# Selective-scan stage: two-chunk lookahead for the projections, and final state sum and output add deferred into the next chunk

A Trainium2 kernel in raw Bass, reviewed for correctness before it was run.

## The reference

~~~python
import numpy as np
import jax
import jax.numpy as jnp
def _softmax(x, axis=-1):
    return jax.nn.softmax(x, axis=axis)
def _gelu(x):
    return jax.nn.gelu(x, approximate=True)
def _silu(x):
    return jax.nn.silu(x)
def _sigmoid(x):
    return jax.nn.sigmoid(x)
def _layernorm(x, axis=-1, eps=1e-5):
    m = jnp.mean(x, axis=axis, keepdims=True)
    v = jnp.var(x, axis=axis, keepdims=True)
    return (x - m) / jnp.sqrt(v + eps)
def _scatter_add(tgt, idx, src, axis=0):
    return tgt.at[idx].add(src)
def _segment_sum(src, seg, n):
    return jax.ops.segment_sum(src, seg, n)
kernel_name = 'mk_conv_seq_d2_conv_nchw192_914bc8'
def setup_inputs(seed: int = 0):
    np.random.seed(seed)
    _w = jnp.asarray
    def _rec_inputs():
        import jax
        import jax.numpy as jnp
        _gk = jax.random.key(seed)
        x = -0.0001538 + 1 * jax.random.normal(jax.random.fold_in(_gk, 1), (8, 192, 64, 64), jnp.float32)
        return x
    x = _rec_inputs()
    def _L0_conv_setup():
        import jax, jax.numpy as jnp
        import numpy as np
        B, C, H, W = (8, 192, 64, 64)
        D_INNER = 192
        N_STATE = 4
        DT_RANK = 12
        K_DIRS = 4
        def _ln_cf(x, w, b, eps=1e-05):
            mu = x.mean(1, keepdims=True)
            var = ((x - mu) ** 2).mean(1, keepdims=True)
            return (x - mu) / jnp.sqrt(var + eps) * w[None, :, None, None] + b[None, :, None, None]
        def _selective_scan(u, dt, A, Bv, Cv):
            def step(h, inp):
                dt_t, u_t, B_t, C_t = inp
                dA = jnp.exp(dt_t[..., None] * A)
                h = dA * h + dt_t[..., None] * B_t[:, :, None, :] * u_t[..., None]
                y = jnp.einsum('bkdn,bkn->bkd', h, C_t)
                return (h, y)
            h0 = jnp.zeros(u.shape[:3] + (A.shape[-1],), u.dtype)
            xs = (jnp.moveaxis(dt, -1, 0), jnp.moveaxis(u, -1, 0), jnp.moveaxis(Bv, -1, 0), jnp.moveaxis(Cv, -1, 0))
            _, ys = jax.lax.scan(step, h0, xs)
            return jnp.moveaxis(ys, 0, -1)
        key = jax.random.key(seed)
        ks = jax.random.split(key, 8)
        s = 0.02
        return {'x': jax.random.normal(ks[0], (B, C, H, W), jnp.float32), 'ln_w': jnp.ones((C,), jnp.float32), 'ln_b': jnp.zeros((C,), jnp.float32), 'in_proj_w': jax.random.normal(ks[1], (2 * D_INNER, C), jnp.float32) * s, 'conv_w': jax.random.normal(ks[2], (D_INNER, 1, 3, 3), jnp.float32) * s, 'conv_b': jnp.zeros((D_INNER,), jnp.float32), 'x_proj_w': jax.random.normal(ks[3], (K_DIRS, DT_RANK + 2 * N_STATE, D_INNER), jnp.float32) * s, 'dt_proj_w': jax.random.normal(ks[4], (K_DIRS, D_INNER, DT_RANK), jnp.float32) * s, 'dt_proj_b': jnp.full((K_DIRS, D_INNER), -4.6, jnp.float32), 'A_log': jnp.log(jnp.broadcast_to(jnp.arange(1, N_STATE + 1, dtype=jnp.float32), (K_DIRS, D_INNER, N_STATE))), 'Ds': jnp.ones((K_DIRS, D_INNER), jnp.float32), 'out_norm_w': jnp.ones((D_INNER,), jnp.float32), 'out_norm_b': jnp.zeros((D_INNER,), jnp.float32), 'out_proj_w': jax.random.normal(ks[5], (C, D_INNER), jnp.float32) * s}
    _L0_conv_all = _L0_conv_setup()
    _L0_conv_in = {k: v for k, v in _L0_conv_all.items() if k in ('ln_w', 'ln_b', 'in_proj_w', 'conv_w', 'conv_b', 'x_proj_w', 'dt_proj_w', 'dt_proj_b', 'A_log', 'Ds', 'out_norm_w', 'out_norm_b', 'out_proj_w', )}
    del _L0_conv_all
    def _L1_conv_setup():
        import jax, jax.numpy as jnp
        import numpy as np
        def _conv1x1(x, w, b):
            return jnp.einsum('oc,bchw->bohw', w, x) + b[None, :, None, None]
        key = jax.random.key(seed)
        ks = jax.random.split(key, 9)
        B, C, O, H, W = (8, 192, 96, 64, 64)
        s_in = 1.0 / np.sqrt(C)
        s_out = 1.0 / np.sqrt(O)
        return {'x': jax.random.normal(ks[0], (B, C, H, W), dtype=jnp.float32), 'g_w': jax.random.normal(ks[1], (O, C), dtype=jnp.float32) * s_in, 'g_b': jax.random.normal(ks[2], (O,), dtype=jnp.float32) * s_in, 'theta_w': jax.random.normal(ks[3], (O, C), dtype=jnp.float32) * s_in, 'theta_b': jax.random.normal(ks[4], (O,), dtype=jnp.float32) * s_in, 'phi_w': jax.random.normal(ks[5], (O, C), dtype=jnp.float32) * s_in, 'phi_b': jax.random.normal(ks[6], (O,), dtype=jnp.float32) * s_in, 'W_w': jax.random.normal(ks[7], (C, O), dtype=jnp.float32) * s_out, 'W_b': jax.random.normal(ks[8], (C,), dtype=jnp.float32) * s_out}
    _L1_conv_all = _L1_conv_setup()
    _L1_conv_in = {k: v for k, v in _L1_conv_all.items() if k in ('g_w', 'g_b', 'theta_w', 'theta_b', 'phi_w', 'phi_b', 'W_w', 'W_b', )}
    del _L1_conv_all
    return {
        "x": x,
        "L0_conv_ln_w": _L0_conv_in["ln_w"],
        "L0_conv_ln_b": _L0_conv_in["ln_b"],
        "L0_conv_in_proj_w": _L0_conv_in["in_proj_w"],
        "L0_conv_conv_w": _L0_conv_in["conv_w"],
        "L0_conv_conv_b": _L0_conv_in["conv_b"],
        "L0_conv_x_proj_w": _L0_conv_in["x_proj_w"],
        "L0_conv_dt_proj_w": _L0_conv_in["dt_proj_w"],
        "L0_conv_dt_proj_b": _L0_conv_in["dt_proj_b"],
        "L0_conv_A_log": _L0_conv_in["A_log"],
        "L0_conv_Ds": _L0_conv_in["Ds"],
        "L0_conv_out_norm_w": _L0_conv_in["out_norm_w"],
        "L0_conv_out_norm_b": _L0_conv_in["out_norm_b"],
        "L0_conv_out_proj_w": _L0_conv_in["out_proj_w"],
        "L1_conv_g_w": _L1_conv_in["g_w"],
        "L1_conv_g_b": _L1_conv_in["g_b"],
        "L1_conv_theta_w": _L1_conv_in["theta_w"],
        "L1_conv_theta_b": _L1_conv_in["theta_b"],
        "L1_conv_phi_w": _L1_conv_in["phi_w"],
        "L1_conv_phi_b": _L1_conv_in["phi_b"],
        "L1_conv_W_w": _L1_conv_in["W_w"],
        "L1_conv_W_b": _L1_conv_in["W_b"],
    }
def reference(x, L0_conv_ln_w, L0_conv_ln_b, L0_conv_in_proj_w, L0_conv_conv_w, L0_conv_conv_b, L0_conv_x_proj_w, L0_conv_dt_proj_w, L0_conv_dt_proj_b, L0_conv_A_log, L0_conv_Ds, L0_conv_out_norm_w, L0_conv_out_norm_b, L0_conv_out_proj_w, L1_conv_g_w, L1_conv_g_b, L1_conv_theta_w, L1_conv_theta_b, L1_conv_phi_w, L1_conv_phi_b, L1_conv_W_w, L1_conv_W_b):
    import jax
    import jax.numpy as jnp
    def _L0_conv_ref(x, ln_w, ln_b, in_proj_w, conv_w, conv_b, x_proj_w, dt_proj_w, dt_proj_b, A_log, Ds, out_norm_w, out_norm_b, out_proj_w):
        import jax, jax.numpy as jnp
        import numpy as np
        B, C, H, W = (8, 192, 64, 64)
        D_INNER = 192
        N_STATE = 4
        DT_RANK = 12
        K_DIRS = 4
        def _ln_cf(x, w, b, eps=1e-05):
            mu = x.mean(1, keepdims=True)
            var = ((x - mu) ** 2).mean(1, keepdims=True)
            return (x - mu) / jnp.sqrt(var + eps) * w[None, :, None, None] + b[None, :, None, None]
        def _selective_scan(u, dt, A, Bv, Cv):
            def step(h, inp):
                dt_t, u_t, B_t, C_t = inp
                dA = jnp.exp(dt_t[..., None] * A)
                h = dA * h + dt_t[..., None] * B_t[:, :, None, :] * u_t[..., None]
                y = jnp.einsum('bkdn,bkn->bkd', h, C_t)
                return (h, y)
            h0 = jnp.zeros(u.shape[:3] + (A.shape[-1],), u.dtype)
            xs = (jnp.moveaxis(dt, -1, 0), jnp.moveaxis(u, -1, 0), jnp.moveaxis(Bv, -1, 0), jnp.moveaxis(Cv, -1, 0))
            _, ys = jax.lax.scan(step, h0, xs)
            return jnp.moveaxis(ys, 0, -1)
        R = dt_proj_w.shape[-1]
        N = A_log.shape[-1]
        xn = _ln_cf(x, ln_w, ln_b)
        xz = jnp.einsum('dc,bchw->bdhw', in_proj_w, xn)
        xc, z = jnp.split(xz, 2, axis=1)
        xc = jax.lax.conv_general_dilated(xc, conv_w, (1, 1), 'SAME', feature_group_count=xc.shape[1])
        xc = jax.nn.silu(xc + conv_b[None, :, None, None])
        Bsz, D, Hh, Ww = xc.shape
        L = Hh * Ww
        x_hw = xc.reshape(Bsz, D, L)
        x_wh = xc.transpose(0, 1, 3, 2).reshape(Bsz, D, L)
        xs = jnp.stack([x_hw, x_wh, x_hw[..., ::-1], x_wh[..., ::-1]], axis=1)
        x_dbl = jnp.einsum('kcd,bkdl->bkcl', x_proj_w, xs)
        dts, Bv, Cv = jnp.split(x_dbl, [R, R + N], axis=2)
        dt = jnp.einsum('kdr,bkrl->bkdl', dt_proj_w, dts) + dt_proj_b[None, :, :, None]
        dt = jax.nn.softplus(dt)
        A = -jnp.exp(A_log)
        ys = _selective_scan(xs, dt, A, Bv, Cv) + Ds[None, :, :, None] * xs
        y = ys[:, 0] + ys[:, 2, :, ::-1] + ys[:, 1].reshape(Bsz, D, Ww, Hh).transpose(0, 1, 3, 2).reshape(Bsz, D, L) + ys[:, 3, :, ::-1].reshape(Bsz, D, Ww, Hh).transpose(0, 1, 3, 2).reshape(Bsz, D, L)
        y = y.reshape(Bsz, D, Hh, Ww)
        y = _ln_cf(y, out_norm_w, out_norm_b)
        y = y * jax.nn.silu(z)
        out = jnp.einsum('cd,bdhw->bchw', out_proj_w, y)
        return x + out
    def _L1_conv_ref(x, g_w, g_b, theta_w, theta_b, phi_w, phi_b, W_w, W_b):
        import jax, jax.numpy as jnp
        import numpy as np
        def _conv1x1(x, w, b):
            return jnp.einsum('oc,bchw->bohw', w, x) + b[None, :, None, None]
        B, C, H, W = x.shape
        O = g_w.shape[0]
        N = H * W
        g_x = _conv1x1(x, g_w, g_b).reshape(B, O, N)
        theta_x = _conv1x1(x, theta_w, theta_b).reshape(B, O, N)
        phi_x = _conv1x1(x, phi_w, phi_b).reshape(B, O, N)
        f1 = jnp.einsum('bon,bom->bnm', theta_x, phi_x)
        f_div_C = jax.nn.softmax(f1, axis=-1)
        y = jnp.einsum('bnm,bom->bon', f_div_C, g_x)
        y = y.reshape(B, O, H, W)
        W_y = _conv1x1(y, W_w, W_b)
        return W_y + x
    def _gn(v, G=32, eps=1e-5):
        B_, C_, H_, W_ = v.shape
        g = v.reshape(B_, G, C_ // G, H_, W_)
        m = jnp.mean(g, axis=(2, 3, 4), keepdims=True)
        s = jnp.var(g, axis=(2, 3, 4), keepdims=True)
        return ((g - m) / jnp.sqrt(s + eps)).reshape(v.shape)
    def _ln_c(v, eps=1e-6):
        m = jnp.mean(v, axis=1, keepdims=True)
        s = jnp.var(v, axis=1, keepdims=True)
        return (v - m) / jnp.sqrt(s + eps)
    def _ln_t(v, eps=1e-5):
        m = jnp.mean(v, axis=-1, keepdims=True)
        s = jnp.var(v, axis=-1, keepdims=True)
        return (v - m) / jnp.sqrt(s + eps)
    def _to_tokens(v):
        B_, C_, H_, W_ = v.shape
        return v.reshape(B_, C_, H_ * W_).transpose(0, 2, 1)
    def _from_tokens(t, like):
        B_, C_, H_, W_ = like.shape
        return t.transpose(0, 2, 1).reshape(B_, C_, H_, W_)
    x = _L0_conv_ref(x, L0_conv_ln_w, L0_conv_ln_b, L0_conv_in_proj_w, L0_conv_conv_w, L0_conv_conv_b, L0_conv_x_proj_w, L0_conv_dt_proj_w, L0_conv_dt_proj_b, L0_conv_A_log, L0_conv_Ds, L0_conv_out_norm_w, L0_conv_out_norm_b, L0_conv_out_proj_w)
    x = _L1_conv_ref(x, L1_conv_g_w, L1_conv_g_b, L1_conv_theta_w, L1_conv_theta_b, L1_conv_phi_w, L1_conv_phi_b, L1_conv_W_w, L1_conv_W_b)
    return x
_drawn_inputs = setup_inputs
def setup_inputs(seed=0):
    import zlib
    import numpy as np
    out = dict(_drawn_inputs(seed))
    spreads = {'L0_conv_ln_w': (1.0, 0.557),
     'L0_conv_ln_b': (0.0, 0.734),
     'L0_conv_conv_b': (0.0, 0.1),
     'L0_conv_dt_proj_b': (-4.599999904632568, 0.6),
     'L0_conv_Ds': (1.0, 0.6),
     'L0_conv_out_norm_w': (1.0, 0.6),
     'L0_conv_out_norm_b': (0.0, 0.588)}
    factors = {'L0_conv_x_proj_w': 64.0,
     'L0_conv_dt_proj_w': 64.0,
     'L0_conv_A_log': 64.0,
     'L1_conv_phi_b': 64.0}
    for name, (base, spread) in spreads.items():
        noise = np.random.default_rng([zlib.crc32(name.encode()), seed]).standard_normal(out[name].shape)
        drawn = base * np.exp(spread * noise) if base else spread * noise
        out[name] = jnp.asarray(drawn.astype(out[name].dtype))
    for name, factor in factors.items():
        out[name] = (out[name] * factor).astype(out[name].dtype)
    return out
~~~

## The kernel before

This version passed the check below.

Parts that the change does not touch are left out, as marked.

~~~python
from contextlib import ExitStack
import numpy as np
import concourse.bass as bass
from concourse import mybir
F32 = mybir.dt.float32
F32R = mybir.dt.float32r
ALU = mybir.AluOpType
ACT = mybir.ActivationFunctionType
AX = mybir.AxisListType
B, C, HH, WW = 8, 192, 64, 64
L = HH * WW
P = 128
R = C - P
NS, RANK, K = 4, 12, 4
O = 96
T = 512
NCH = L // T
RPC = T // WW
NX = RANK + 2 * NS
NT = NS + NS // 2
NP = NT // 2
LO = 32
PW = WW + 2
G = K * NCH
MT = L // P
MP = MT // 2
ALOG_MAX = 85.0
V_LNW, V_LNB, V_CB, V_DS, V_ONW, V_ONB, V_WB = 0, 2, 4, 6, 14, 16, 18
V_A, V_TAP, V_TB, V_PB, NV = 20, 44, 62, 63, 64
def build(nc, nb, x, vec, w_in, w_x, w_dt, sel, fold, ident, w_out, w_att, gb, w_w, out):
# ... lines 31 to 33 left out
    with ctx:
        def sb(name, shape, dt=F32, where=ctx):
            return where.enter_context(nc.sbuf_tensor(name, shape, dt))
        def sem(name):
            return ctx.enter_context(nc.semaphore(name))
# ... lines 39 to 69 left out
        Y = [pad0, pad1]
# ... lines 71 to 120 left out
        dA = sb("dA", [P, 2, 2, T], where=scx)
        bs = sb("bs", [P, 2, 2, T], where=scx)
        dbu = sb("dbu", [P, 2, 2, T], where=scx)
        h = sb("h", [P, 2, NT, T], where=scx)
        hc = sb("hc", [P, 2, T], where=scx)
        scx.close()
        ps = ctx.enter_context(nc.psum_tensor("ps", [P, 8, T], F32))
# ... lines 128 to 130 left out
        stages = 4
        def barrier(eng, b, n):
            eng.sem_inc(mark, 1)
            eng.drain().then_inc(stage_done, 1)
            eng.wait_ge(stage_done, b * (5 * stages) + (5 * (n + 1) + 5))
            eng.sem_inc(mark, 1)
        S = {n: sem(n) for n in (
            "consts_set", "borders_set", "scan_set", "att_set", "thc_set",
# ... lines 139 to 141 left out
            "xdbl_ready", "xd_ready", "xhi_ready", "xlo_ready", "dtpre_ready", "soft_ready", "res_ready", "sp_ready",
            "dt_ready", "du_ready", "dA_ready", "bbc_ready", "bs_ready", "cbc_ready", "dbu_ready", "scan_link",
            "hc_ready", "summed", "y_added", "zero_h",
            "yt_ready", "mix_link", "gated_ready", "mixed", "x1_ready", "phi_ready", "phf_ready", "phh_ready", "phl_ready",
            "gt_ready", "gth_ready", "gtl_ready",
            "theta_ready", "thf_ready", "thh_ready", "thl_ready", "top_ready", "top_read", "nmx_ready", "shift_ready",
            "thc_ready", "st_ready", "pf_ready", "ph_ready", "pl_ready", "pv_ready", "yraw_ready", "rden_ready",
            "rb_ready", "yn_ready", "wy_ready", "fin_ready", "out_stored")}
        block = ctx.enter_context(nc.Block())
        LOADS = [(vecs[:, :], vec), (win0[:, :], w_in[0:P]), (win1[:, :], w_in[P:C]), (wx0[:, :], w_x[0:P]), (wx1[:, :], w_x[P:2 * P]),
                 (wdt[:, :], w_dt), (foldw[:, :], fold), (eye[:, :], ident), (wo0[:, :], w_out[0:P]), (wo1[:, :], w_out[P:C]),
                 (wa0[:, :], w_att[0:P]), (wa1[:, :], w_att[P:C]), (gbr[:, :], gb), (ww[:, :], w_w), (gate[0:64, 0, 0:12 * P], sel)]
        NL = 16 * len(LOADS)
        def run_chunks(eng, b, body):
            def place(k, n):
                return n if k < 2 else NCH - 1 - n
            for k in range(K):
                with eng.Fori(0, NCH // 2 - 1) as cc:
                    for e in range(2):
                        n = cc * 2 + e
                        body(k, place(k, n), e, b * G + n + k * NCH, k, place(k, n + 1), False)
                for n in (NCH - 2, NCH - 1):
                    nk, nn = (k, n + 1) if n + 1 < NCH else (k + 1, 0)
                    body(k, place(k, n), n % 2, b * G + (k * NCH + n), nk, place(nk, nn), nk == K)
        def run_project(eng, step):
            step(-1, 1, "n")
            step(0, 0, "np")
            step(1, 1, "np")
            step(2, 0, "npc")
            with eng.Fori(0, (NCH - 4) // 2) as cc:
                for e in range(2):
                    step(cc * 2 + (3 + e), (3 + e) % 2, "npcu")
            step(NCH - 1, 1, "pcu")
            step(NCH, 0, "cu")
            step(NCH + 1, 1, "cu")
            step(NCH + 2, 0, "u")
        def run_mix(eng, step):
            step(-1, 1, "n")
            step(0, 0, "np")
            with eng.Fori(0, (NCH - 4) // 2) as cc:
                for e in range(2):
                    step(cc * 2 + (1 + e), (1 + e) % 2, "np")
            step(NCH - 3, 1, "np")
            step(NCH - 2, 0, "np")
            step(NCH - 1, 1, "p")
        def run_attend(eng, attend):
            attend(0, 0, False, True)
            with eng.Fori(0, (NCH - 2) // 2) as cc:
                for e in range(2):
                    attend(cc * 2 + (1 + e), (1 + e) % 2, True, True)
            attend(NCH - 1, 1, True, False)
        TOPS = [0] + [1] * 10 + [2] * 3 + [0] * 2
        FIRST_TOP = [sum(TOPS[:m]) for m in range(MP)]
        assert sum(TOPS) == MP
        LAG = 2
        RB_AT, WY_AT, WR_AT = 4, 7, 9
        @block.sync
        def _(sp):
# ... lines 200 to 202 left out
            barrier(sp, 0, -1)
            with sp.Fori(0, nb) as b:
                def loads(n):
                    with sp.Fori(0, NCH // 2) as cc:
                        for q in range(2):
                            i = (b * 2 + n) * NCH + cc * 2 + q
                            sp.wait_ge(S["x_free"], i + 1)
                            sl = bass.ds((cc * 2 + q) * T, T)
                            sp.dma_start(xa[:, q, :], xr[b, 0:P, sl]).then_inc(S[f"x_loaded{q}"], 16)
                            sp.dma_start(xb[:, q, :], xr[b, P:C, sl]).then_inc(S[f"x_loaded{q}"], 16)
# ... lines 213 to 216 left out
                barrier(sp, b, 2)
                with sp.Fori(0, NCH) as c:
                    sp.wait_ge(S["fin_ready"], (b * NCH + c) * 2 + 4)
                    sl = bass.ds(c * T, T)
# ... lines 221 to 225 left out
        def _(pe):
            mm = pe.matmul
            barrier(pe, 0, -1)
            def mean_of(bank, a, r, s):
                mm(ps[:, bank, :], avg[:, :], a, start=True, stop=False)
                mm(ps[:, bank, :], avg[0:R, :], r, start=False, stop=True).then_inc(S[s], 1)
            with pe.Fori(0, nb) as b:
                def two(bank, part):
                    w0 = slice(part * P, part * P + P)
                    mm(ps[:, bank, :], win0[:, w0], na[:, :], start=True, stop=False)
                    return mm(ps[:, bank, :], win1[:, w0], nb_[:, :], start=False, stop=True)
                def step(c, par, which):
                    i, j = b * NCH + c, b * NCH + (c + 1)
# ... lines 239 to 256 left out
                barrier(pe, b, 0)
                def xdbl(k, c, g):
                    pe.wait_ge(S["xlo_ready"], g + 1)
                    order = k % 2
                    mm(flat(ps[0:64, 0, :]), wx0[:, k * 64:k * 64 + 64], chunk(u[:, 0], c, order), start=True, stop=False,
                       skip_group_check=True)
                    mm(flat(ps[0:64, 0, :]), wx1[:, k * 64:k * 64 + 64], chunk(u[:, 1], c, order), start=False,
                       stop=True, skip_group_check=True).then_inc(S["xdbl_ready"], 1)
                def dtproj(k, g):
                    pe.wait_ge(S["xd_ready"], g + 1)
                    pe.wait_ge(S["dt_ready"], g + 1)
# ... lines 268 to 271 left out
                def spread(what, q, par):
                    base = 0 if what == "B" else NT
                    bank = 2 if what == "B" else 4
                    for e in range(2):
                        j = base + 2 * q + e
                        m = mm(ps[:, bank + e, :], selr[:, j * P:(j + 1) * P], xhl[par][:, :], start=True, stop=True)
                    m.then_inc(S["bbc_ready" if what == "B" else "cbc_ready"], 1)
                def sumstates(q, g, s):
                    pe.wait_ge(S["hc_ready"], s + 2)
                    if q == 0:
                        pe.wait_ge(S["y_added"], g + 1)
                    for e in range(2):
                        if q < 2:
                            m = mm(ps[:, 1, :], eye[:, :], hc[:, e, :], start=(q == 0 and e == 0),
                                   stop=(q == 1 and e == 1))
                        else:
                            m = mm(ps[R:P, 0, :], foldw[:, :], hc[:, e, :], start=(e == 0), stop=(e == 1),
                                   skip_group_check=True)
                    m.then_inc(S["summed"], 1)
                def body(k, c, par, g, nk, ncx, last):
                    for q in range(NP):
                        s = g * NP + q
                        if q == 0 and not last:
                            xdbl(nk, ncx, g + 1)
                        if not (last and q == NP - 1):
                            if q == NP - 1:
                                pe.wait_ge(S["xlo_ready"], g + 3)
                            pe.wait_ge(S["bs_ready"], s + 2)
                            spread("B", (q + 1) % NP, par if q < NP - 1 else 1 - par)
                        pe.wait_ge(S["hc_ready"], s + 2)
                        spread("C", q, par)
                        if q > 0:
                            sumstates(q - 1, g, s)
                        if q == 0 and not last:
                            dtproj(nk, g + 1)
                    sumstates(NP - 1, g, g * NP + NP)
                g_0 = b * G
                xdbl(0, 0, g_0)
                dtproj(0, g_0)
                pe.wait_ge(S["xlo_ready"], g_0 + 2)
                spread("B", 0, 0)
                run_chunks(pe, b, body)
                barrier(pe, b, 1)
                def step(c, par, which):
                    i, j = b * NCH + c, b * NCH + (c + 1)
                    n = (b * 2 + 1) * NCH + (c + 1)
                    q = 1 - par
                    if "n" in which:
                        pe.wait_ge(S["yt_ready"], j + 1)
                        mean_of(0, pad0[:, bass.ds((c + 1) * T, T)], yt[:, q, :], "mean_ready")
                    if "p" in which:
                        pe.wait_ge(S["gated_ready"], i * 2 + 4)
                        for bank, lo, hi in ((2, 0, P), (3, P, C)):
                            mm(ps[0:hi - lo, bank, :], wo0[:, lo:hi], oa[:, :], start=True, stop=False)
                            m = mm(ps[0:hi - lo, bank, :], wo1[:, lo:hi], ob[:, :], start=False, stop=True)
                        m.then_inc(S["mixed"], 1)
                    if "n" in which:
                        pe.wait_ge(S["sq_ready"], n * 2 + 2)
                        mean_of(1, sqa[:, :], sqb[:, :], "var_ready")
                    if "p" in which:
                        pe.wait_ge(S["x1_ready"], i * 2 + 2)
                        pe.wait_ge(S["phl_ready"], i + 1)
                        mm(ps[0:O, 4, :], wa0[:, O:2 * O], na[:, :], start=True, stop=False)
                        mm(ps[0:O, 4, :], wa1[:, O:2 * O], nb_[:, :], start=False, stop=True)\
                            .then_inc(S["phi_ready"], 1)
                        pe.wait_ge(S["gtl_ready"], i + 1)
                        for t in range(T // P):
                            dst = ps[:, 5, t * P:t * P + O]
                            mm(dst, na[:, t * P:(t + 1) * P], wa0[:, 2 * O:3 * O], start=True, stop=False)
                            mm(dst, nb_[:, t * P:(t + 1) * P], wa1[:, 2 * O:3 * O], start=False, stop=False)
                            m = mm(dst, ones[0:1, :], gbr[:, :], start=False, stop=True)
                        m.then_inc(S["gt_ready"], 1)
                run_mix(pe, step)
                barrier(pe, b, 2)
                def theta(c, i, before):
                    if before:
                        pe.wait_ge(S["fin_ready"], i * 2 - 2)
                    mm(ps[0:O, 7, :], wa0[:, 0:O], pad0[:, bass.ds(c * T, T)], start=True, stop=False)
                    mm(ps[0:O, 7, :], wa1[:, 0:O], pad1[0:R, bass.ds(c * T, T)], start=False, stop=True)\
                        .then_inc(S["theta_ready"], 1)
                def top(j, i):
# ... lines 353 to 366 left out
                def scores(mp, i, par):
# ... lines 368 to 371 left out
                    for e in range(2):
                        m = 2 * mp + e
                        dst = ps[:, 2 * (mp % 2) + e, :]
                        kk = phh[:, m * P:(m + 1) * P]
                        mm(dst, kk, thc[par][0][:, :], start=True, stop=False)
                        mm(dst, phl[:, m * P:(m + 1) * P], thc[par][0][:, :], start=False, stop=False)
                        q = mm(dst, kk, thc[par][1][:, :], start=False, stop=True)
                    q.then_inc(S["st_ready"], 1)
                def weigh(mp, i):
# ... lines 381 to 384 left out
                    for e in range(2):
                        m = 2 * mp + e
                        dst = ps[0:O + 1, 4, :]
                        mm(dst, gth[:, m, :], ph[:, mp % 2, e, :], start=(m == 0), stop=False)
                        mm(dst, gtl[:, m, :], ph[:, mp % 2, e, :], start=False, stop=False)
                        q = mm(dst, gth[:, m, :], pl[:, mp % 2, e, :], start=False, stop=(m == MT - 1))
# ... lines 391 to 402 left out
                i_0 = b * NCH
                def attend(c, par, before, nxt):
                    i = i_0 + c
                    for mp in range(MP):
# ... lines 407 to 416 left out
                        if before:
# ... lines 418 to 423 left out
                            if mp == WR_AT:
                                output(i - 1, 1)
                        if nxt and mp == MP - 2:
                            if before:
                                pe.wait_ge(S["fin_ready"], i * 2 + 2)
                            shift(i + 1)
                theta(0, i_0, False)
                for j in range(MP):
                    top(j, i_0)
                shift(i_0)
                run_attend(pe, attend)
                last = i_0 + (NCH - 1)
                for mp in range(MP - LAG, MP):
                    weigh(mp, last)
                spread_den(last)
                output(last, 0)
                output(last, 1)
                barrier(pe, b, 3)
        @block.scalar
        def _(act):
            A = act.activation
            act.preload_act_table_set("natural_log_exp_and_others")
            act.wait_ge(s_load, NL)
            A(selr[:, :], gate[0:64, 0, 0:12 * P], ACT.Copy)
            act.wait_ge(S["consts_set"], 1)
            A(negA[:, :], negA[:, :], ACT.Exp).then_inc(S["consts_set"], 1)
            barrier(act, 0, -1)
            with act.Fori(0, nb) as b:
# ... lines 452 to 455 left out
                def deviation(n):
# ... lines 457 to 459 left out
                    A(rstd[:, :], lnv[:, :], ACT.Exp, scale=-0.5).then_inc(S["rstd_ready"], 1)
                def sigmoid(dst, src, name, at):
                    A(dst, src, ACT.Exp, scale=-1.0).then_inc(S[name], 1)
                    act.wait_ge(S[name], at + 1)
                    A(dst, dst, ACT.Ln, bias=1.0).then_inc(S[name], 1)
                    act.wait_ge(S[name], at + 2)
                    A(dst, dst, ACT.Exp, scale=-1.0).then_inc(S[name], 1)
                def step(c, par, which):
# ... lines 468 to 479 left out
                        sigmoid(zs[:, :, :], ps[:, 4:6, :], "zs_ready", i * 3)
                    if "n" in which:
                        deviation(n)
                    if "p" in which:
                        act.wait_ge(S["xc_ready"], i + 1)
                        for r in range(2):
                            A(padi[r][:, bass.ds(c * RPC + 1, RPC), 1:1 + WW], flat(ps[:, 2 + r, :]), ACT.Copy)\
                                .then_inc(S["pre_copied"], 1)
                        for r in range(2):
                            A(u[:, r, bass.ds(c * T, T)], ps[:, 2 + r, :], ACT.Identity,
                              bias=vecs[:, V_CB + r:V_CB + r + 1],
                              scale=vecs[:, V_TAP + 9 * r + 4:V_TAP + 9 * r + 5]).then_inc(S["tap_ready"], 1)
                run_project(act, step)
                barrier(act, b, 0)
                act.wait_ge(S["scan_set"], b + 1)
                def front_copy(par, g):
                    act.wait_ge(S["xdbl_ready"], g + 1)
                    act.wait_ge(S["dtpre_ready"], g + 1)
                    A(xd[0:NX, :], ps[0:NX, 0, :], ACT.Copy).then_inc(S["xd_ready"], 1)
                    act.wait_ge(S["summed"], g * NP + 1)
                    A(xhl[par][:, :], ps[0:64, 0, :], ACT.Copy).then_inc(S["xhi_ready"], 1)
                def front_soft(g):
                    act.wait_ge(S["dtpre_ready"], g + 2)
                    A(za[:, :, :], ps[:, 6:8, :], ACT.Abs).then_inc(S["soft_ready"], 1)
                    act.wait_ge(S["soft_ready"], g * 3 + 1)
                    A(za[:, :, :], za[:, :, :], ACT.Exp, scale=-1.0).then_inc(S["soft_ready"], 1)
                    act.wait_ge(S["soft_ready"], g * 3 + 2)
                    A(zl[:, :, :], za[:, :, :], ACT.Ln, bias=1.0).then_inc(S["soft_ready"], 1)
                def decay(k, q, s, g, slot):
                    if q == 0:
                        act.wait_ge(S["dt_ready"], g + 2)
                    act.wait_ge(S["hc_ready"], s + 1)
                    for e in range(2):
                        j = 2 * q + e
                        A(dA[:, slot, e, :], dt[:, 0 if j < NS else 1, :], ACT.Exp,
                          scale=negA[:, k * NT + j:k * NT + j + 1]).then_inc(S["dA_ready"], 1)
                    act.wait_ge(S["bbc_ready"], s + 1)
                    act.wait_ge(S["dbu_ready"], s + 1)
                    A(bs[:, slot, :, :], ps[:, 2:4, :], ACT.Copy).then_inc(S["bs_ready"], 1)
                def body(k, c, par, g, nk, ncx, last):
                    for q in range(NP):
                        s = g * NP + q
                        if q == 0 and not last:
                            front_copy(1 - par, g + 1)
                        if not (last and q == NP - 1):
                            decay(k if q < NP - 1 else nk, (q + 1) % NP, s + 1, g + (q == NP - 1),
                                  (par * NP + q + 1) % 2)
                        if q == 0 and not last:
                            front_soft(g + 1)
                g_0 = b * G
                front_copy(0, g_0)
                front_soft(g_0)
                decay(0, 0, g_0 * NP, g_0, 0)
                run_chunks(act, b, body)
                barrier(act, b, 1)
                def copy_rem(c, q):
                    A(yt[:, q, :], pad1[R:P, bass.ds(c * T, T)], ACT.Copy).then_inc(S["yt_ready"], 1)
                def step(c, par, which):
                    i, j = b * NCH + c, b * NCH + (c + 1)
                    n = (b * 2 + 1) * NCH + (c + 1)
                    if "n" in which:
                        squares(n)
                        deviation(n)
                    if "p" in which:
                        act.wait_ge(S["x1_ready"], i * 2 + 2)
                        A(pad0[:, bass.ds(c * T, T)], na[:, :], ACT.Copy)
                        A(pad1[0:R, bass.ds(c * T, T)], nb_[:, :], ACT.Copy)
                        act.wait_ge(S["phi_ready"], i + 1)
                        A(phf[:, :], ps[0:O, 4, :], ACT.Identity, bias=vecs[0:O, V_PB:V_PB + 1])\
                            .then_inc(S["phf_ready"], 1)
                        act.wait_ge(S["phf_ready"], i + 1)
                        A(phh[0:O, bass.ds(c * T, T)], phf[:, :], ACT.Copy).then_inc(S["phh_ready"], 1)
                        if not isinstance(c, int) or c + 2 < NCH:
                            copy_rem(c + 2, par)
                        act.wait_ge(S["gt_ready"], i + 1)
                        A(gth[:, bass.ds(c * 4, 4), 0:O], ps[:, 5, :].rearrange("p (t n) -> p t n", n=P)[:, :, 0:O],
                          ACT.Copy).then_inc(S["gth_ready"], 1)
                        act.wait_ge(S["phl_ready"], i + 2)
                act.wait_ge(S["att_set"], b * 4 + 4)
# ... lines 559 to 562 left out
                def split_theta(i):
# ... lines 564 to 566 left out
                    act.wait_ge(S["thf_ready"], i + 1)
                    A(thn[0][:, :], thf[:, :], ACT.Copy).then_inc(S["thh_ready"], 1)
                def take_theta(i, par):
                    act.wait_ge(S["thl_ready"], i + 1)
                    A(thc[par][0][0:O, :], thn[0][:, :].bitcast(F32), ACT.Copy)
                    A(thc[par][1][0:O, :], thn[1][:, :].bitcast(F32), ACT.Copy)
                    act.wait_ge(S["shift_ready"], i + 1)
                    A(thc[par][0][O:O + 1, :], ps[O:O + 1, 7, :], ACT.Copy).then_inc(S["thc_ready"], 1)
                def read_sum(i):
                    act.wait_ge(S["pv_ready"], i * MP + (MP + 2))
                    act.wait_ge(S["yn_ready"], i + 1)
                    A(yraw[:, :], ps[0:O + 1, 4, :], ACT.Copy).then_inc(S["yraw_ready"], 1)
                i_0 = b * NCH
                def attend(c, par, before, nxt):
                    i = i_0 + c
                    for mp in range(MP):
# ... lines 583 to 585 left out
                        A(pf[:, mp % 2, :, :], ps[:, 2 * (mp % 2):2 * (mp % 2) + 2, :], ACT.Exp)\
                            .then_inc(S["pf_ready"], 1)
                        if mp == 0 and nxt:
                            split_theta(i + 1)
                        if mp == LAG and before:
                            read_sum(i - 1)
                        act.wait_ge(S["pf_ready"], s + 3)
                        act.wait_ge(S["pv_ready"], s + 1)
                        A(ph[:, mp % 2, :, :], pf[:, mp % 2, :, :], ACT.Copy).then_inc(S["ph_ready"], 1)
                        if mp == MP - 1 and nxt:
                            take_theta(i + 1, 1 - par)
                split_theta(i_0)
# ... lines 598 to 603 left out
        def _(pool):
# ... lines 605 to 609 left out
            with pool.Fori(0, nb) as b:
# ... lines 611 to 633 left out
                def residue(g):
                    pool.wait_ge(S["res_ready"], g * 2 + 2)
                    pool.wait_ge(S["soft_ready"], g * 3 + 3)
                    pool.tensor_tensor(zl[:, :, :], zl[:, :, :], ze[:, :, :], ALU.add).then_inc(S["sp_ready"], 1)
                def times_u(k, c, g):
                    pool.wait_ge(S["dt_ready"], g + 2)
                    pool.wait_ge(S["dbu_ready"], g * NP + 2)
                    for r in range(2):
                        m = pool.tensor_tensor(flat(du[:, r, :]), flat(dt[:, r, :]), chunk(u[:, r], c, k % 2), ALU.mult)
                        m.then_inc(S["du_ready"], 1)
                    pool.wait_ge(S["du_ready"], g * 2 + 2)
                def drive(q, s, slot):
                    pool.wait_ge(S["bs_ready"], s + 2)
                    pool.wait_ge(S["hc_ready"], s + 1)
                    r = 0 if 2 * q < NS else 1
                    pool.tensor_tensor(dbu[:, slot, :, :], bs[:, slot, :, :],
                                       du[:, r:r + 1, :].to_broadcast([P, 2, T]), ALU.mult).then_inc(S["dbu_ready"], 1)
                def body(k, c, par, g, nk, ncx, last):
                    for q in range(NP):
                        s = g * NP + q
                        if q == NP - 1 and not last:
                            times_u(nk, ncx, g + 1)
                        if not (last and q == NP - 1):
                            drive((q + 1) % NP, s + 1, (par * NP + q + 1) % 2)
                        if q == 0 and not last:
                            residue(g + 1)
                g_0 = b * G
                residue(g_0)
                times_u(0, 0, g_0)
                drive(0, g_0 * NP, 0)
                run_chunks(pool, b, body)
                barrier(pool, b, 1)
                barrier(pool, b, 2)
                barrier(pool, b, 3)
        @block.vector
        def _(dve):
            TT, TS, STT = dve.tensor_tensor, dve.tensor_scalar, dve.scalar_tensor_tensor
            dve.wait_ge(s_load, NL)
            TS(negA[:, :], vecs[:, V_A:V_A + K * NT], ALOG_MAX, None, ALU.min).then_inc(S["consts_set"], 1)
            for r in range(2):
                dve.tensor_reduce(dsum[:, r:r + 1], vecs[:, V_DS + 4 * r:V_DS + 4 * r + 4], AX.X, ALU.add)
            dve.wait_ge(S["consts_set"], 2)
            TS(negA[:, :], negA[:, :], -1.0, None, ALU.mult)
            for name, n in (("x_free", 2), ("fin_ready", 2), ("gated_ready", 2), ("norm_ready", 2), ("gate_ready", 1), ("tap_ready", 2), ("u_ready", 1),
                            ("xlo_ready", 1), ("dt_ready", 1), ("hc_ready", 2), ("summed", 4), ("y_added", 1),
                            ("bs_ready", 1), ("dbu_ready", 2), ("dtpre_ready", 1), ("phl_ready", 1), ("gtl_ready", 1),
                            ("top_read", 1), ("pf_ready", 2), ("yraw_ready", 1), ("pv_ready", 2), ("pl_ready", 2),
                            ("yn_ready", 1), ("out_stored", 32)):
# ... lines 682 to 686 left out
            with dve.Fori(0, nb) as b:
# ... lines 688 to 705 left out
                def step(c, par, which):
# ... lines 707 to 714 left out
                    if "c" in which:
                        dve.wait_ge(S["borders_set"], b * 8 + 8)
                        if isinstance(c, int) and c > NCH:
                            dve.wait_ge(S["tap_ready"], (b * NCH + (c - 2)) * 2 + 4)
                        else:
                            dve.wait_ge(S["tap_ready"], (b * NCH + (c - 1)) * 2 + 4)
                        convolve(0, c - 2)
# ... lines 722 to 746 left out
                def softplus(g):
                    dve.wait_ge(S["sp_ready"], g + 1)
                    STT(dt[:, :, :], ps[:, 6:8, :], 0.0, zl[:, :, :], ALU.max, ALU.add).then_inc(S["dt_ready"], 1)
                def scans(k, par, q, s, slot):
                    step = -1 if k >= 2 else 1
                    end = T - 1 if step == 1 else 0
                    dve.wait_ge(S["dA_ready"], s * 2 + 2)
                    dve.wait_ge(S["dbu_ready"], s + 3)
                    for e in range(2):
                        j = 2 * q + e
                        dve.tensor_tensor_scan(h[:, par, j, ::step], dA[:, slot, e, ::step], dbu[:, slot, e, ::step],
                                               h[:, 1 - par, j, end:end + 1], ALU.mult, ALU.add)\
                            .then_inc(S["scan_link"], 1)
                def times_c(par, q, s):
                    dve.wait_ge(S["scan_link"], s * 2 + 2)
                    dve.wait_ge(S["cbc_ready"], s + 1)
                    dve.wait_ge(S["summed"], s + 4)
                    TT(hc[:, :, :], h[:, par, 2 * q:2 * q + 2, :], ps[:, 4:6, :], ALU.mult).then_inc(S["hc_ready"], 1)
                def add_y(k, c, g):
                    dve.wait_ge(S["summed"], g * NP + (NP + 4))
                    if isinstance(c, int) or k >= 2:
                        dve.sem_inc(mark, 1)
                    for r, (lo, bank) in enumerate(((0, 1), (R, 0))):
                        y = chunk(Y[r], c, k % 2, lo, P)
                        if k == 0:
                            ins = STT(y, chunk(u[:, r], c, 0, lo, P), dsum[lo:P, r:r + 1], flat(ps[lo:P, bank, :]),
                                      ALU.mult, ALU.add)
                        else:
                            ins = TT(y, flat(ps[lo:P, bank, :]), y, ALU.add)
                    ins.then_inc(S["y_added"], 1)
                def body(k, c, par, g, nk, ncx, last):
                    for q in range(NP):
                        s = g * NP + q
                        scans(k, par, q, s, (par * NP + q) % 2)
                        times_c(par, q, s)
                        if q == 0 and not last:
                            low_half(1 - par, g + 1)
                            residue(g + 1)
                        if q == 1 and not last:
                            dve.wait_ge(S["dA_ready"], g * NT + NT)
                            dve.wait_ge(S["du_ready"], g * 2 + 2)
                            softplus(g + 1)
                    add_y(k, c, g)
                    if nk != k and not last:
                        end = T - 1 if nk < 2 else 0
                        dve.memset(h[:, par, :, end:end + 1], 0.0).then_inc(S["zero_h"], 1)
                        dve.wait_ge(S["zero_h"], b * (K + 1) + (k + 3))
                        dve.sem_inc(mark, 1)
                g_0 = b * G
                low_half(0, g_0)
                residue(g_0)
                softplus(g_0)
                run_chunks(dve, b, body)
                barrier(dve, b, 1)
                for t, v in ((phh[O:O + 1, :], 1.0), (phl[O:O + 1, :], 0.0), (gth[:, :, O:O + 1], 1.0),
                             (gtl[:, :, O:O + 1], 0.0)):
                    dve.memset(t.bitcast(F32), v).then_inc(S["att_set"], 1)
                def step(c, par, which):
                    i, j = b * NCH + c, b * NCH + (c + 1)
                    n = (b * 2 + 1) * NCH + (c + 1)
                    if "n" in which:
                        dve.wait_ge(S["gated_ready"], j * 2 + 2)
                        deviate(n, pad0[:, bass.ds((c + 1) * T, T)], yt[:, 1 - par, :])
                    if "p" in which:
                        dve.wait_ge(S["mixed"], i + 1)
                        dve.wait_ge(S[f"x_loaded{par}"], (b * 2 + 1) * (16 * NCH) + (c - par) * 16 + 32)
                        dve.wait_ge(S["gtl_ready"], i + 1)
                        TT(na[:, :], ps[:, 2, :], xa[:, par, :], ALU.add).then_inc(S["x1_ready"], 1)
                        TT(nb_[:, :], ps[0:R, 3, :], xb[:, par, :], ALU.add).then_inc(S["x1_ready"], 1)
                        dve.wait_ge(S["x1_ready"], i * 2 + 2)
                        dve.sem_inc(S["x_free"], 1)
                    if "n" in which:
                        dve.wait_ge(S["rstd_ready"], n * 2 + 2)
                        at = j * 4
                        link(TT(da[:, :], da[:, :], rstd[:, :], ALU.mult), "mix_link", at + 1)
                        link(TT(db[:, :], db[:, :], rstd[0:R, :], ALU.mult), "mix_link", at + 2)
                        link(TS(da[:, :], da[:, :], vecs[:, V_ONW:V_ONW + 1], vecs[:, V_ONB:V_ONB + 1],
                                ALU.mult, ALU.add), "mix_link", at + 3)
                        link(TS(db[:, :], db[:, :], vecs[0:R, V_ONW + 1:V_ONW + 2], vecs[0:R, V_ONB + 1:V_ONB + 2],
                                ALU.mult, ALU.add), "mix_link", at + 4)
                        sl = bass.ds((c + 1) * T, T)
                        TT(oa[:, :], da[:, :], gate[:, 0, sl], ALU.mult).then_inc(S["gated_ready"], 1)
# ... lines 829 to 843 left out
                def top(j, i):
                    dve.wait_ge(S["top_ready"], i * MP + (j + 1))
                    dve.tensor_reduce(mx[:, j // 4, j % 4:j % 4 + 1], ps[:, 5:7, :], AX.XY, ALU.max)\
                        .then_inc(S["top_read"], 1)
                def negate(i, first=False):
                    dve.wait_ge(S["top_read"], i * MP + MP + 1)
                    if not first:
                        dve.wait_ge(S["shift_ready"], i)
                    dve.tensor_reduce(nmx[:, :], mx[:, :, :], AX.X, ALU.max, negate=True).then_inc(S["nmx_ready"], 1)
# ... lines 853 to 869 left out
                i_0 = b * NCH
                def attend(c, par, before, nxt):
                    i = i_0 + c
                    for mp in range(MP):
# ... lines 874 to 903 left out
def kernel(x, L0_conv_ln_w, L0_conv_ln_b, L0_conv_in_proj_w, L0_conv_conv_w, L0_conv_conv_b, L0_conv_x_proj_w,
# ... lines 905 to 909 left out
    vec = np.zeros((P, NV), np.float32)
    def put(col, v, twice=False):
        v = f(v)
        vec[:, col] = v[:P]
# ... lines 914 to 953 left out
    aps = [nc.dram_tensor(n, a.shape, F32, kind="ExternalInput").ap() for n, a in arrays.items()]
    res = nc.dram_tensor("out", [_nb, C, HH, WW], F32, kind="ExternalOutput").ap()
# ... lines 956 to 960 left out
~~~

## The change

The change deepens the software pipeline of the scan stage. The x-projection and dt-projection for chunk g+2 are issued during chunk g, and the last state sum and the `add_y` of chunk g-1 move into the first step of chunk g, so that the tensor and vector engines stop meeting at each chunk's end. ScalarE's front end is split into `copy_xd`, `copy_high` and `front_soft`, and `decay` copies B out of PSUM before it computes the exponentials. `run_chunks` now passes each body its previous, next and after-next chunk, with two chunks peeled at each end of every direction.

~~~diff
--- before.py
+++ after.py
@@ -153,17 +153,23 @@
                  (wa0[:, :], w_att[0:P]), (wa1[:, :], w_att[P:C]), (gbr[:, :], gb), (ww[:, :], w_w), (gate[0:64, 0, 0:12 * P], sel)]
         NL = 16 * len(LOADS)
         def run_chunks(eng, b, body):
             def place(k, n):
-                return n if k < 2 else NCH - 1 - n
+                if isinstance(n, int):
+                    k, n = k + n // NCH, n % NCH
+                    if not 0 <= k < K:
+                        return None
+                return k, (n if k < 2 else NCH - 1 - n)
+            def one(k, n, e, at):
+                body(k, e, b * G + (at + k * NCH), place(k, n - 1), place(k, n + 1), place(k, n + 2))
             for k in range(K):
-                with eng.Fori(0, NCH // 2 - 1) as cc:
+                for n in (0, 1):
+                    one(k, n, n, n)
+                with eng.Fori(0, NCH // 2 - 2) as cc:
                     for e in range(2):
-                        n = cc * 2 + e
-                        body(k, place(k, n), e, b * G + n + k * NCH, k, place(k, n + 1), False)
+                        one(k, cc * 2 + (2 + e), e, cc * 2 + (2 + e))
                 for n in (NCH - 2, NCH - 1):
-                    nk, nn = (k, n + 1) if n + 1 < NCH else (k + 1, 0)
-                    body(k, place(k, n), n % 2, b * G + (k * NCH + n), nk, place(nk, nn), nk == K)
+                    one(k, n, n % 2, n)
         def run_project(eng, step):
             step(-1, 1, "n")
             step(0, 0, "np")
             step(1, 1, "np")
@@ -287,31 +293,35 @@
                         else:
                             m = mm(ps[R:P, 0, :], foldw[:, :], hc[:, e, :], start=(e == 0), stop=(e == 1),
                                    skip_group_check=True)
                     m.then_inc(S["summed"], 1)
-                def body(k, c, par, g, nk, ncx, last):
+                def body(k, par, g, before, nxt, after):
                     for q in range(NP):
                         s = g * NP + q
-                        if q == 0 and not last:
-                            xdbl(nk, ncx, g + 1)
-                        if not (last and q == NP - 1):
+                        if nxt or q < NP - 1:
                             if q == NP - 1:
                                 pe.wait_ge(S["xlo_ready"], g + 3)
                             pe.wait_ge(S["bs_ready"], s + 2)
                             spread("B", (q + 1) % NP, par if q < NP - 1 else 1 - par)
                         pe.wait_ge(S["hc_ready"], s + 2)
                         spread("C", q, par)
                         if q > 0:
                             sumstates(q - 1, g, s)
-                        if q == 0 and not last:
-                            dtproj(nk, g + 1)
-                    sumstates(NP - 1, g, g * NP + NP)
+                        elif before:
+                            sumstates(NP - 1, g, s)
+                        if q == 1 and after:
+                            xdbl(*after, g + 2)
+                        if q == 2 and after:
+                            dtproj(after[0], g + 2)
                 g_0 = b * G
                 xdbl(0, 0, g_0)
                 dtproj(0, g_0)
+                xdbl(0, 1, g_0 + 1)
+                dtproj(0, g_0 + 1)
                 pe.wait_ge(S["xlo_ready"], g_0 + 2)
                 spread("B", 0, 0)
                 run_chunks(pe, b, body)
+                sumstates(NP - 1, g_0 + G - 1, (g_0 + G) * NP)
                 barrier(pe, b, 1)
                 def step(c, par, which):
                     i, j = b * NCH + c, b * NCH + (c + 1)
                     n = (b * 2 + 1) * NCH + (c + 1)
@@ -491,12 +501,13 @@
                               scale=vecs[:, V_TAP + 9 * r + 4:V_TAP + 9 * r + 5]).then_inc(S["tap_ready"], 1)
                 run_project(act, step)
                 barrier(act, b, 0)
                 act.wait_ge(S["scan_set"], b + 1)
-                def front_copy(par, g):
+                def copy_xd(g):
                     act.wait_ge(S["xdbl_ready"], g + 1)
                     act.wait_ge(S["dtpre_ready"], g + 1)
                     A(xd[0:NX, :], ps[0:NX, 0, :], ACT.Copy).then_inc(S["xd_ready"], 1)
+                def copy_high(par, g):
                     act.wait_ge(S["summed"], g * NP + 1)
                     A(xhl[par][:, :], ps[0:64, 0, :], ACT.Copy).then_inc(S["xhi_ready"], 1)
                 def front_soft(g):
                     act.wait_ge(S["dtpre_ready"], g + 2)
@@ -505,31 +516,36 @@
                     A(za[:, :, :], za[:, :, :], ACT.Exp, scale=-1.0).then_inc(S["soft_ready"], 1)
                     act.wait_ge(S["soft_ready"], g * 3 + 2)
                     A(zl[:, :, :], za[:, :, :], ACT.Ln, bias=1.0).then_inc(S["soft_ready"], 1)
                 def decay(k, q, s, g, slot):
+                    act.wait_ge(S["bbc_ready"], s + 1)
+                    act.wait_ge(S["dbu_ready"], s + 1)
+                    A(bs[:, slot, :, :], ps[:, 2:4, :], ACT.Copy).then_inc(S["bs_ready"], 1)
                     if q == 0:
                         act.wait_ge(S["dt_ready"], g + 2)
                     act.wait_ge(S["hc_ready"], s + 1)
                     for e in range(2):
                         j = 2 * q + e
                         A(dA[:, slot, e, :], dt[:, 0 if j < NS else 1, :], ACT.Exp,
                           scale=negA[:, k * NT + j:k * NT + j + 1]).then_inc(S["dA_ready"], 1)
-                    act.wait_ge(S["bbc_ready"], s + 1)
-                    act.wait_ge(S["dbu_ready"], s + 1)
-                    A(bs[:, slot, :, :], ps[:, 2:4, :], ACT.Copy).then_inc(S["bs_ready"], 1)
-                def body(k, c, par, g, nk, ncx, last):
+                def body(k, par, g, before, nxt, after):
                     for q in range(NP):
                         s = g * NP + q
-                        if q == 0 and not last:
-                            front_copy(1 - par, g + 1)
-                        if not (last and q == NP - 1):
-                            decay(k if q < NP - 1 else nk, (q + 1) % NP, s + 1, g + (q == NP - 1),
+                        if nxt or q < NP - 1:
+                            decay(k if q < NP - 1 else nxt[0], (q + 1) % NP, s + 1, g + (q == NP - 1),
                                   (par * NP + q + 1) % 2)
-                        if q == 0 and not last:
-                            front_soft(g + 1)
+                        if q == 0 and nxt:
+                            copy_high(1 - par, g + 1)
+                        if q == 1 and after:
+                            copy_xd(g + 2)
+                        if q == 2 and after:
+                            front_soft(g + 2)
                 g_0 = b * G
-                front_copy(0, g_0)
+                copy_xd(g_0)
+                copy_high(0, g_0)
                 front_soft(g_0)
+                copy_xd(g_0 + 1)
+                front_soft(g_0 + 1)
                 decay(0, 0, g_0 * NP, g_0, 0)
                 run_chunks(act, b, body)
                 barrier(act, b, 1)
                 def copy_rem(c, q):
@@ -647,16 +663,16 @@
                     pool.wait_ge(S["hc_ready"], s + 1)
                     r = 0 if 2 * q < NS else 1
                     pool.tensor_tensor(dbu[:, slot, :, :], bs[:, slot, :, :],
                                        du[:, r:r + 1, :].to_broadcast([P, 2, T]), ALU.mult).then_inc(S["dbu_ready"], 1)
-                def body(k, c, par, g, nk, ncx, last):
+                def body(k, par, g, before, nxt, after):
                     for q in range(NP):
                         s = g * NP + q
-                        if q == NP - 1 and not last:
-                            times_u(nk, ncx, g + 1)
-                        if not (last and q == NP - 1):
+                        if q == NP - 1 and nxt:
+                            times_u(*nxt, g + 1)
+                        if nxt or q < NP - 1:
                             drive((q + 1) % NP, s + 1, (par * NP + q + 1) % 2)
-                        if q == 0 and not last:
+                        if q == 0 and nxt:
                             residue(g + 1)
                 g_0 = b * G
                 residue(g_0)
                 times_u(0, 0, g_0)
@@ -773,31 +789,33 @@
                                       ALU.mult, ALU.add)
                         else:
                             ins = TT(y, flat(ps[lo:P, bank, :]), y, ALU.add)
                     ins.then_inc(S["y_added"], 1)
-                def body(k, c, par, g, nk, ncx, last):
+                def body(k, par, g, before, nxt, after):
                     for q in range(NP):
                         s = g * NP + q
                         scans(k, par, q, s, (par * NP + q) % 2)
                         times_c(par, q, s)
-                        if q == 0 and not last:
+                        if q == 0 and before:
+                            add_y(*before, g - 1)
+                        if q == 0 and nxt:
                             low_half(1 - par, g + 1)
                             residue(g + 1)
-                        if q == 1 and not last:
+                        if q == 1 and nxt:
                             dve.wait_ge(S["dA_ready"], g * NT + NT)
                             dve.wait_ge(S["du_ready"], g * 2 + 2)
                             softplus(g + 1)
-                    add_y(k, c, g)
-                    if nk != k and not last:
-                        end = T - 1 if nk < 2 else 0
+                    if nxt and nxt[0] != k:
+                        end = T - 1 if nxt[0] < 2 else 0
                         dve.memset(h[:, par, :, end:end + 1], 0.0).then_inc(S["zero_h"], 1)
                         dve.wait_ge(S["zero_h"], b * (K + 1) + (k + 3))
                         dve.sem_inc(mark, 1)
                 g_0 = b * G
                 low_half(0, g_0)
                 residue(g_0)
                 softplus(g_0)
                 run_chunks(dve, b, body)
+                add_y(K - 1, 0, g_0 + G - 1)
                 barrier(dve, b, 1)
                 for t, v in ((phh[O:O + 1, :], 1.0), (phl[O:O + 1, :], 0.0), (gth[:, :, O:O + 1], 1.0),
                              (gtl[:, :, O:O + 1], 0.0)):
                     dve.memset(t.bitcast(F32), v).then_inc(S["att_set"], 1)
~~~

## The check

The check is the build for the chip, then a run in the instruction-level simulator with its race detector on. The run must end, and the outputs must be finite and agree with the reference within bounds. The ways it can end:

A. it passes
B. a data race: two accesses to the same memory (SBUF, PSUM or DRAM) that nothing orders, a PSUM bank conflict among them
C. a semaphore race: a wait that different increments can meet, or an increment or clear that is not ordered with a wait and can change what the wait sees
D. deadlock or hang: instructions wait on each other for ever, whether the build finds the cycle, the simulator stops, or the run times out
E. NaN or inf turns up in an output or on the way
F. wrong values: finite, but they differ from the reference by more than the check allows
G. a read of memory that was never written or still holds another tile's data, or an access out of bounds
H. the build refuses the kernel: no space, an operand or instruction that the hardware rules do not allow, or a check of the builder such as low-precision accumulation
I. the chip stops the program with an error

## The review, before the run

Constants: NP=3, NT=6, NCH=8, G=32, s=3g+q.

**Chunk walk.** The loop has 2 trips and covers n=2..5, so n-1..n+2 stays in 1..7. The peeled chunks use the integer path. `place(1, 8)` gives (2, 7), `place(1, -1)` gives (0, 7), and the ends give None. The final `add_y(K - 1, 0, ...)` names the right chunk. Parity and slots are unchanged. Safe.

**Counts per batch.** `xdbl`, `dtproj`, `copy_xd` and `front_soft` run 2+30 times. `copy_high`, `low_half` and `softplus` run 1+31 times. `summed` gets 32+32+31+1=96. All match the waits.

**PSUM bank 0, partitions 0:64.** `xdbl(g+2)` waits `xlo_ready` >= g+3. With the initial 1, this means `low_half(g+1)` is done, and that itself follows `copy_high(g+1)`. `copy_xd(g+1)` was already observed by `dtproj(g+1)`. Safe.

**Bank 0, partitions 64:128, and bank 1.** `sumstates(0, g)` waits `y_added` >= g+1, so `add_y(g-1)` has read both. The deferred `sumstates(2)` for chunk g-1 follows the wait of chunk g-1's own `sumstates(0)`. Halves of bank 0 lie in different quadrants. Safe.

**Banks 6 and 7, za, zl, ze.** `dtproj(g+2)` waits `dt_ready` >= g+3, so `softplus(g+1)` is done, and behind it both `residue` steps. `front_soft(g+2)` waits for that `dtproj`. Safe.

**xd, xhl, dt, du, bs, dA, dbu, hc.** `copy_xd(g+2)` waits `dtpre_ready` >= g+3. `copy_high(g+1)` waits for 3g sums, which follow the last spread of chunk g-1. The guards on dt, du, bs, dA, dbu and hc keep their values. Safe.

**Deadlock.** Within chunk g, `dtproj(g+2)` needs `copy_xd(g+2)` and `softplus(g+1)`. The latter needs dA of s=3g+2 and `front_soft(g+1)`, all earlier in their streams. `decay` of 3g+3 needs only `softplus(g+1)`, `hc` and `dbu` of 3g+1 and the B spread. The prologue resolves similarly. No cycle found.

**h at a change of direction: the least trusted place.** The body now runs `times_c(par, 2, s)` and then directly

`dve.memset(h[:, par, :, end:end+1], 0.0)`

`times_c` reads `h[:, par, 2 * q:2 * q + 2, :]`, so at q=2 it reads states 4 and 5 over all 512 columns. The memset writes column `end` of all six states in the same half: column 511 going into k=1, column 0 going into k=2 and k=3.

The old body had `add_y(k, c, g)` between them. Take g=7, s=23. Its wait was `summed` >= 7*3+7=28, four initial plus 24 sums. The 24th sum waits `hc_ready` >= 24+2=26, two initial plus 24 products, so `times_c(23)` had completed before the memset. Moving `add_y` into chunk 8 removes that proof.

The only waits left on VectorE in that step stand before the product. `scan_link` covers the scans' writes to h, not the product's read. The wait on `zero_h` comes after the memset and protects only the next scan.

Both instructions are on VectorE. In-order streaming would probably give the right numbers, but the kernel elsewhere does not rely on program order for a write after a read. `times_u` makes Pool wait on its own `dbu_ready` before it overwrites du. The mix step makes VectorE wait on its own `gated_ready` before `deviate`, apparently for reuse of da and db. The Trainium skill's page "VectorE: DVE Perf Modes" says that the drain between vector instructions does not fence data. A detector that wants completion proved would report this read/write pair at the end of k=0.

**Numerics and dtypes.** Arithmetic and accumulation order are unchanged. The has_written groups of bank 0 stay in separate quadrants. No new uninitialised read.

Chances: A 27%, B 60%, C 3%, D 4%, E 1%, F 2%, G 1%, H 2%, I 0%.

Forecast: B

## The result

The version failed with a data race.

~~~text
RaceCondition: Single-core race (core 0)
WRITE(h) without proper synchronization with prior op READ(h) which is DVE instruction #296, but this WRITE is only synchronized with DVE instructions through #295.
Prior Instruction I-8924 : DVE TensorTensor wait:S[summed]>=R[DVE_tmp_8921] out=[dt.float32@hc_set:[[1024, 128], [1, 1024]]] in=[dt.float32@h_set+5120:[[6144, 128], [1, 1024]], dt.float32@ps_set+2048:[[4096, 128], [1, 1024]]] op=AluOpType.mult  update:S[hc_ready]++1
Current Instruction I-8925 : DVE Memset out=[dt.float32@h_set+3583:[[6144, 128], [512, 6]]] mode=Const constant=0  update:S[zero_h]++1
~~~

## The repair

A later version passed the same check. Against the failing version:

~~~diff
--- before.py
+++ after.py
@@ -800,18 +800,20 @@
                         if q == 0 and nxt:
                             low_half(1 - par, g + 1)
                             residue(g + 1)
                         if q == 1 and nxt:
                             dve.wait_ge(S["dA_ready"], g * NT + NT)
                             dve.wait_ge(S["du_ready"], g * 2 + 2)
                             softplus(g + 1)
                     if nxt and nxt[0] != k:
                         end = T - 1 if nxt[0] < 2 else 0
+                        dve.wait_ge(S["hc_ready"], g * NP + (NP + 2))
+                        dve.sem_inc(mark, 1)
                         dve.memset(h[:, par, :, end:end + 1], 0.0).then_inc(S["zero_h"], 1)
                         dve.wait_ge(S["zero_h"], b * (K + 1) + (k + 3))
                         dve.sem_inc(mark, 1)
                 g_0 = b * G
                 low_half(0, g_0)
                 residue(g_0)
                 softplus(g_0)
                 run_chunks(dve, b, body)
                 add_y(K - 1, 0, g_0 + G - 1)
~~~

## Why

**The lines.** In the failing version, the scan body on VectorE ends, at a change of direction, with `times_c(par, q, s)` at `q` = 2 followed directly by

`dve.memset(h[:, par, :, end:end + 1], 0.0)`

`times_c` reads `h[:, par, 2 * q:2 * q + 2, :]`. Nothing between the two waits for that read to finish.

**Reading the message.** `h` is `[P, 2, NT, T]`, which is 2·6·512 = 6144 elements per partition. The read starts at 5120 = 3072 + 4·512 and covers 1024 elements. That is `par` = 1, states 4 and 5, so the `q` = 2 product.

The write starts at 3583 = 3072 + 511 and steps 512 six times. That is column 511 of all six states in the same half. It touches 3583, 4095, 4607, 5119, 5631 and 6143, and the last two lie inside the read.

Column 511 means `end = T - 1`. That needs `nxt[0] < 2` and a change of `k`, so this is the end of k=0, at position g=7, s=23 of a batch's chunks.

**Why the read is not covered.** The last waits before the memset belong to the product itself.

- `scan_link` >= s*2+2 proves the scans finished. In code order the second scan is the last engine instruction before the product, which fits "only synchronized with DVE instructions through #295".
- `summed` >= s+4 = 27 (first batch's numbers) means four initial plus 23 sums. The 23rd sum waited `hc_ready` >= 25, so the products through s=22 are proved done. That clears states 0 to 3, but not the product of s=23. The C spread behind the product's third wait, `cbc_ready`, waited for the same 25.
- The wait on `zero_h` comes after the memset.

**Why it passed before.** `add_y(k, c, g)` stood between the two lines and waits `summed` >= 7·3+7 = 28. The 24th sum waits `hc_ready` >= 26, two initial plus 24 products, so product 23 was finished. The change moved `add_y` and this wait into the first step of chunk 8, after the memset. The wait existed for the PSUM sums, but it also protected `h`.

**The repair.** `dve.wait_ge(S["hc_ready"], g * NP + (NP + 2))` gives 21+5 = 26 for g=7, which is exactly the last product of the chunk. The product raises `hc_ready` itself, so this is a true order of completion; with it and the `sem_inc` after it the check passed. It waits on an earlier instruction of the same stream, so it cannot add a cycle. It sits inside `if nxt and nxt[0] != k`, so it covers all three changes of direction. The other two, which clear column 0, have the same gap by the code, but the message names only one pair.

The added `dve.sem_inc(mark, 1)` repeats what the kernel does after the wait on `zero_h`. Whether the wait alone would satisfy the check was not run.

The repair leaves the lookahead, the split of ScalarE's front end, the reordered `decay` and the deferred sums and adds as they were. The later version passes with them, so they are not at fault apart from the moved wait.

**Not settled.** No run shows what values the unordered memset would have produced.

## On a chip

Nothing shown settles it: the Trainium skill's page "VectorE: DVE Perf Modes" measures stale data for a read after a write on VectorE without a semaphore, and says the drain is not a data fence, but gives no measurement for a write by a later instruction after a read. If the memset did overtake the product's reads, column 511 or 0 of states 4 and 5 would enter the last product as zero and those output terms would be lost.

## The review in hindsight

The review named the cause and the right letter. The step that decided it was to ask what the moved call had been ordering besides its own data: "Moving `add_y` into chunk 8 removes that proof." It backed this with the chain `summed` >= 28, 24th sum, `hc_ready` >= 26, and with the remark that the remaining waits "stand before the product".

The message agrees with it: states 4 and 5, column 511, end of k=0.

It also argued from the kernel's own habits, the `dbu_ready` wait on Pool and the `gated_ready` wait on VectorE, that a write after a read on one engine is not left to program order here. That was sound evidence for how the detector would judge the pair.

One limit of the evidence: the page it cites measures a read after a write, so it supports the detector's rule for this pair only by analogy. The areas it called safe were borne out by the later version, which kept them and passed.

## What to carry to other kernels

When a deferral moves a call to a later loop step, list every wait inside that call and every later instruction that relied on it, including buffers the call never touches. An engine's write that reuses a buffer needs a wait or an explicit drain that proves the last read complete; a wait standing before that read proves only what came earlier. Two instructions on VectorE are not exempt: this check rejected a VectorE write after a VectorE read, and the version with a wait on the reader's own semaphore, followed by a `sem_inc` on `mark`, passed.
